# A change to a kernel

A Trainium2 kernel in raw Bass. Each change is traced through the code before it is run; then its result is given, and at the end why.

## The inputs

The reference program's inputs, by name, type and shape:

~~~text
x: float32 [32, 64, 128]
ctx_1024: float32 [32, 64, 128]
mask_Bx1xS2_ik1: int32 [32, 1, 64]
L0_xattn_Wq: float32 [128, 128]
L0_xattn_bq: float32 [128]
L0_xattn_Wk: float32 [128, 128]
L0_xattn_bk: float32 [128]
L0_xattn_Wv: float32 [128, 128]
L0_xattn_bv: float32 [128]
L0_xattn_Wo: float32 [128, 128]
L0_xattn_bo: float32 [128]
L0_ffn_wg: float32 [128, 8]
L0_ffn_w1: float32 [8, 128, 512]
L0_ffn_b1: float32 [8, 512]
L0_ffn_w2: float32 [8, 512, 128]
L0_ffn_b2: float32 [8, 128]
L1_xattn_Wq: float32 [128, 128]
L1_xattn_bq: float32 [128]
L1_xattn_Wk: float32 [128, 128]
L1_xattn_bk: float32 [128]
L1_xattn_Wv: float32 [128, 128]
L1_xattn_bv: float32 [128]
L1_xattn_Wo: float32 [128, 128]
L1_xattn_bo: float32 [128]
L1_xattn_g0: float32 [128]
L1_xattn_beta0: float32 [128]
L1_ffn_W: float32 [32, 128, 128]
L1_ffn_b: float32 [32, 128]
L1_ffn_ids: int32 [8]
L1_ffn_weights: float32 [8]
~~~

## The kernel

This version passes the check below. Parts that the changes do not touch are left out, as marked.

~~~python
from contextlib import ExitStack
import numpy as np
import concourse.bass as bass
from concourse import mybir
F32 = mybir.dt.float32
BF16 = mybir.dt.bfloat16
F16 = mybir.dt.float16
I32 = mybir.dt.int32
ALU = mybir.AluOpType
ACT = mybir.ActivationFunctionType
AX = mybir.AxisListType.X
P = 128
SEQS, LEN, D = 32, 64, 128
TOKENS = SEQS * LEN
TILES = TOKENS // P
PER = 2
GROUPS = TILES // PER
GC = PER * P
NSEQ = PER * P // LEN
TOPK = int(np.log(LEN))
PAD = 68
EXPERTS, HID = 8, 512
HC = HID // P
CAP = -(-2 * TOKENS // EXPERTS)
SLOTS = EXPERTS * CAP
SC = CAP // P
CHUNKS = EXPERTS * SC
PAIRS = 2 * TILES
MARKS = (6, 13, 19)
ACT_FROM, POOL_FROM = 19, 27
STEP = CAP + P
TO_P = 1.5 * 2.0 ** 23 * P
WARM_UP = 13
AHEAD = 5
ADAPTERS, PICKS = 32, 8
EPS = 1e-5
GATE_EPS = 1e-9
SCALE = float(1.0 / np.sqrt(np.float32(D)))
SENTINEL = -3e38
CHOSEN = 3e38
MASKED = -1e9
FOREIGN = -1e30
def dft_constants():
    t = np.arange(LEN)
    fwd = np.zeros((P, 2, 2, 32))
    c1 = np.zeros((2, 2, 32, 2, LEN))
    c2 = np.zeros((2, 2, 32, 2, LEN))
    for b in range(2):
        rows = slice(b * LEN, (b + 1) * LEN)
        for k in range(32):
            cos, sin = np.cos(2 * np.pi * k * t / LEN), np.sin(2 * np.pi * k * t / LEN)
            last = np.cos(np.pi * t)
            fwd[rows, 0, b, k] = cos
            fwd[rows, 1, b, k] = sin if k else last
            w = (2.0 if k else 1.0) / LEN
            c1[0, b, k, b] = w * cos
            c1[1, b, k, b] = w * (cos if k else last)
            if k:
                c2[0, b, k, b] = w * sin
                c2[1, b, k, b] = -w * sin
    return fwd.reshape(P, P), c1.reshape(P, P), c2.reshape(P, P)
def constants():
    fwd, c1, c2 = dft_constants()
    before = np.triu(np.ones((P, P)), 1)
# ... lines 65 to 69 left out
    small[:, 48:64] = 1 + np.arange(P)[:, None] + P * np.arange(TILES)[None, :]
    small[:, 64:96] = (STEP * np.arange(EXPERTS)[:, None] + P * np.arange(SC)[None, :]).reshape(1, CHUNKS)
    seg = np.ones((P, EXPERTS, 2 * TILES))
    seg[:, :, 0] = 0.0
# ... lines 74 to 76 left out
def build(nc, x, ctx, mask, Wq0, bq0, Wk0, bk0, Wv0, bv0, Wo0, bo0, wg, w1, b1, w2, b2,
          Wq1, bq1, Wk1, bk1, Wv1, bv1, Wo1, bo1, g0, beta0, WA, bA, ids, weights, consts, out):
    es = ExitStack()
    with es:
        def sb(name, shape, dt=F32):
            return es.enter_context(nc.sbuf_tensor(name, shape, dt))
        def pb(name):
            return es.enter_context(nc.psum_tensor(name, [P, 512], F32))
        def sem(name):
            return es.enter_context(nc.semaphore(name))
        xbuf = nc.dram_tensor("expert_rows_in", [1 + TOKENS, D], F32, kind="Internal").ap()
        ybuf = nc.dram_tensor("expert_rows_out", [SLOTS, D], F32, kind="Internal").ap()
        cst = sb("cst", [P, 8 * P + EXPERTS * 2 * TILES])
        ident = cst[:, 0:128]
        fwd = cst[:, 128:256]
        c1 = cst[:, 256:384]
        c2 = cst[:, 384:512]
        before = cst[:, 512:640]
# ... lines 95 to 121 left out
        before16 = sb("before16", [P, P], BF16)
        ones16 = sb("ones16", [P, P], BF16)
        st1 = sb("st1", [P, TILES, 6])
        mv1 = sb("mv1", [P, TILES, 2])
# ... lines 126 to 156 left out
        first = sb("first", [P, 2, TILES])
# ... lines 158 to 177 left out
        w1_g = sb("w1_g", [P, HID])
        xr_g = sb("xr_g", [P, 2, SC, D])
        xrT_g = sb("xrT_g", [P, CAP])
# ... lines 181 to 233 left out
        bank = [pb(f"bank{i}") for i in range(8)]
# ... lines 235 to 314 left out
        s_kv_ev = sem("s_kv_ev")
# ... lines 316 to 323 left out
        s_wrep = sem("s_wrep")
        s_xrT = sem("s_xrT")
        s_xrT_ev = sem("s_xrT_ev")
        s_w1c = sem("s_w1c")
        s_f1 = sem("s_f1")
        s_gelu = sem("s_gelu")
        s_f2 = sem("s_f2")
        s_y = sem("s_y")
        s_y_out = sem("s_y_out")
        s_var3 = sem("s_var3")
        s_rstd3_ok = sem("s_rstd3_ok")
        s_x2 = sem("s_x2")
        s_x2T = sem("s_x2T")
        s_x2T_ev = sem("s_x2T_ev")
        s_off2 = sem("s_off2")
        s_x2b_ev = sem("s_x2b_ev")
        s_scr = sem("s_scr")
        s_scr_read = sem("s_scr_read")
        s_scr_max = sem("s_scr_max")
        s_p_ok = sem("s_p_ok")
        s_pT = sem("s_pT")
        s_pT_ev = sem("s_pT_ev")
        s_pv = sem("s_pv")
        s_squared = sem("s_squared")
        s_x3 = sem("s_x3")
        s_x3T = sem("s_x3T")
        s_x3T_ev = sem("s_x3T_ev")
        s_off3 = sem("s_off3")
        s_x3b_ev = sem("s_x3b_ev")
        s_ad = sem("s_ad")
        s_fin = sem("s_fin")
        s_out_done = [sem(f"s_out_done{i}") for i in range(2)]
        s_xr_in = [sem(f"s_xr_in{i}") for i in range(2)]
        g_in = [sem(f"s_gather{i}") for i in range(AHEAD + 1)]
        def tiles(t, g):
            return t[:, bass.ds(PER * g, PER), :]
        def tokens_of(ap):
            return ap.rearrange("(t b) l d -> (b l) t d", b=2)
        block = es.enter_context(nc.Block())
        LAST = GROUPS - 1
        PARTS = (slice(0, 4), slice(4, 8), slice(8, 16))
        def sweep(step, lag):
            for j in range(GROUPS + lag):
                step(j, j)
        def out_bank(k):
            return 6 if k < GROUPS else 0
        def on(k, lag):
            return lag <= k <= LAST + lag
        @block.sync
        def _(sp):
            xv, cv = tokens_of(x), tokens_of(ctx)
            sp.dma_start(x_all[:, 0:4], xv[:, 0:4]).then_inc(s_x_in0, 16)
            sp.dma_start(cst[:], consts).then_inc(s_c_in, 16)
            sp.dma_start(ctx_all[:, 0:4], cv[:, 0:4]).then_inc(s_ctx_in0, 16)
            for w, dst in ((Wv0, wv0k0[:, 0:D]), (Wk0, wv0k0[:, D:2 * D]), (Wq0, wq0[:]), (Wo0, wo0[:])):
                sp.dma_start(dst, w).then_inc(s_w0_in, 16)
            sp.dma_start(x_all[:, 4:8], xv[:, 4:8]).then_inc(s_x_in1, 16)
            sp.dma_start(x_all[:, 8:16], xv[:, 8:16]).then_inc(s_x_in2, 16)
            sp.dma_start(ctx_all[:, 4:16], cv[:, 4:16]).then_inc(s_ctx_in1, 16)
            sp.dma_start(bv0_c[:], bv0.unsqueeze(1)).then_inc(s_bv0_in, 16)
            sp.dma_start(vo_b[:], bo0.partition_broadcast(P)).then_inc(s_bv0_in, 16)
            for w, dst in ((Wq1, wq1), (Wk1, wk1), (Wv1, wv1), (Wo1, wo1)):
                sp.dma_start(dst[:], w).then_inc(s_l1w_in, 16)
            sp.dma_start(rows36[0:32, :], b1.rearrange("e (c h) -> (e c) h", c=HC)).then_inc(s_rows_in, 16)
            for i, b in enumerate((bq1, bk1, bv1, bo1)):
                sp.dma_start(rows36[32 + i:33 + i, :], b.unsqueeze(0)).then_inc(s_rows_in, 16)
            sp.dma_start(wg_s[:], wg).then_inc(s_wg_in, 16)
            sp.dma_start(ids_b[:], ids.partition_broadcast(P)).then_inc(s_ad_in, 16)
            sp.dma_start(w_b[:], weights.partition_broadcast(P)).then_inc(s_ad_in, 16)
            sp.dma_start(ids_c[:], ids.unsqueeze(1)).then_inc(s_ad_in, 16)
            sp.dma_start(w_c[:], weights.unsqueeze(1)).then_inc(s_ad_in, 16)
            sp.dma_start(w1_all[:], w1.rearrange("e d h -> d e h")).then_inc(s_w1_in, 16)
            sp.wait_ge(s_pset, 7)
            sp.dma_start(xbuf[0:1, :], zeros[:]).then_inc(s_zf_out, 16)
            sp.dma_start(w2_all[:], w2.rearrange("e (c h) d -> h e c d", c=HC)).then_inc(s_w2_in, 16)
            sp.dma_start(b2_b[:].rearrange("p e d -> p (e d)"),
                         b2.rearrange("e d -> (e d)").partition_broadcast(P)).then_inc(s_b2_in, 16)
# ... lines 401 to 406 left out
            with sp.Fori(0, EXPERTS) as e:
                sp.wait_ge(s_y, e + 1)
                sp.dma_start(ybuf[bass.ds(e * CAP, CAP), :].rearrange("(c p) d -> p c d", c=SC), y_g[:]
                             ).then_inc(s_y_out, 16)
            ov = tokens_of(out)
# ... lines 412 to 420 left out
        def _(pool):
            pool.memset(biasf[:], 0.0).then_inc(s_pset, 1)
            pool.memset(ones16[:], 1.0).then_inc(s_pset, 1)
            pool.memset(bias3[:], 0.0).then_inc(s_pset, 1)
            pool.wait_ge(s_pset, 1)
# ... lines 426 to 431 left out
            def deviation(part):
                cols = PARTS[part]
                pool.wait_ge(s_var1, part + 1)
                pool.tensor_tensor(rstd1[:, cols], ve1[:, cols], neghalf[:, cols], ALU.pow).then_inc(s_rstd1, 1)
            deviation(0)
            deviation(1)
            def step(j, k):
                if k == 1:
                    deviation(2)
                if on(k, 2):
# ... lines 442 to 444 left out
                    pool.tensor_tensor(tiles(x_all, j - 2), tiles(x_all, j - 2),
                                       vo_b[:].unsqueeze(1).to_broadcast([P, PER, D]), ALU.add).then_inc(s_xb, 1)
                if on(k, 3):
                    pool.wait_ge(s_var2, j - 2)
                    cols = bass.ds(PER * (j - 3), PER)
                    pool.tensor_tensor(rstd2[:, cols], ve2[:, cols], neghalf[:, 0:PER], ALU.pow).then_inc(s_rstd2_ok, 1)
                    pool.wait_ge(s_rstd2_ok, j - 2)
                    if k > 3:
                        pool.wait_ge(s_xh2_out, 16 * (j - 3))
                    for t in range(PER):
                        i = PER * (j - 3) + t
                        last = pool.tensor_scalar(xh2_g[:, t, :], x1_all[:, i, :], mv2[:, i, 0:1], rstd2[:, i:i + 1],
                                                  ALU.subtract, ALU.mult)
                    last.then_inc(s_xh2, 1)
                if 3 <= k < 6:
                    if k == 3:
                        pool.wait_ge(s_ad_in, 64)
                        pool.wait_ge(s_aidx, 1)
                        pool.indirect_dma_start(out=b_sel[0:PICKS, :], out_offset=None, in_=bA,
                                                in_offset=bass.IndirectOffsetOnAxis(ap=ids_c[:], axis=0)
                                                ).then_inc(s_abg, 16)
                    for i in range(3 * (k - 3), min(3 * (k - 3) + 3, PICKS)):
                        pool.indirect_dma_start(out=a_rows[:, i, :], out_offset=None,
                                                in_=WA.rearrange("a o d -> (a o) d"),
                                                in_offset=bass.IndirectOffsetOnAxis(ap=a_idx[:, i:i + 1], axis=0)
                                                ).then_inc(s_ag, 16)
            sweep(step, 3)
            pool.wait_ge(s_place, 1)
            for i in range(POOL_FROM, PAIRS):
                pool.tensor_scalar(hot_place[:, i, :], minus_count[:], minus_place[:, i // TILES, i % TILES:i % TILES + 1],
                                   row_id[:, i % TILES:i % TILES + 1], ALU.is_equal, ALU.mult).then_inc(s_marked_pool, 1)
            pool.wait_ge(s_row_of, 1)
            pool.wait_ge(s_zf_out, 16)
            pool.wait_ge(s_xh2_out, 16 * GROUPS)
            for e in range(EXPERTS):
                if e > 1:
                    pool.wait_ge(s_xrT, e - 1)
                for c in range(SC):
                    pool.indirect_dma_start(out=xr_g[:, e % 2, c, :], out_offset=None, in_=xbuf,
                                            in_offset=bass.IndirectOffsetOnAxis(
                                                ap=row_of[:, e * SC + c:e * SC + c + 1], axis=0)
                                            ).then_inc(s_xr_in[e % 2], 16)
            pool.wait_ge(s_vec_in, 16)
            pool.wait_ge(s_y_out, 16 * EXPERTS)
            def gather(t):
                for k in range(2):
                    pool.indirect_dma_start(out=y_all[:, t, k, :], out_offset=None, in_=ybuf,
                                            in_offset=bass.IndirectOffsetOnAxis(
                                                ap=from_slot[:, k, t:t + 1], axis=0)
                                            ).then_inc(g_in[t % len(g_in)], 16)
            def step(j, k):
                if k < GROUPS + 3:
                    pool.wait_ge(s_var3, j + 1)
                    rows = slice(0 if k < GROUPS else 1 if k < GROUPS + 2 else 2,
                                 3 if k > 2 else 2 if k == 2 else 1)
                    pool.tensor_tensor(rstd3[:, rows, :], ve3[:, rows, :],
                                       neghalf[:, 0:3 * PER].rearrange("p (n t) -> p n t", n=3)[:, rows, :],
                                       ALU.pow).then_inc(s_rstd3_ok, 1)
                for t in range(PER * k + AHEAD, min(PER * k + AHEAD + PER, TILES)):
                    gather(t)
            for t in range(AHEAD):
                gather(t)
            for j in range(GROUPS + 3):
                step(j, j)
        @block.scalar
        def _(act):
            act.wait_ge(s_warm, 1)
            act.activation(warm[:, 0:1], warm[:, 1:2], ACT.Exp)
            act.wait_ge(s_pset, 1)
            for i, b in ((0, bq0), (1, bk0)):
                act.dma_start(biasf[0:65:32, i * D:(i + 1) * D], b.partition_broadcast(3)).then_inc(s_b0_in, 16)
            act.wait_ge(s_pset, 7)
            def normalise(j):
                for t in range(PER):
                    last = act.activation(xh_g[:, t, :], x_all[:, bass.ds(PER * j + t, 1), :].rearrange("p a d -> p (a d)"),
                                          ACT.Identity, bias=nmr1[:, bass.ds(PER * j + t, 1)],
                                          scale=rstd1[:, bass.ds(PER * j + t, 1)])
                last.then_inc(s_xh, 1)
            act.wait_ge(s_nmr1, 1)
            normalise(0)
            def turned_ctx(j):
                act.wait_ge(s_ctxT, j + 1)
                act.activation(tiles(kT_all, j), bank[1 + j % 2][:, 0:GC].rearrange("p (t k) -> p t k", t=PER),
                               ACT.Copy).then_inc(s_ctxT_ev, 1)
            def step(j, k):
                if on(k, 0):
                    act.wait_ge(s_dft, j + 1)
                    if k > 0:
                        act.wait_ge(s_proj, j)
                    act.activation(xcf_g[:].rearrange("p n t f -> p (n t f)"), bank[0][:, :], ACT.Copy
                                   ).then_inc(s_dft_ev, 1)
                if on(k, 2):
                    act.wait_ge(s_sT, j - 1)
                    if k > 2:
                        act.wait_ge(s_spec, j - 2)
                    act.activation(sT_g[:], bank[4][:, 0:GC], ACT.Copy).then_inc(s_sT_ev, 1)
                if on(k, 1):
                    act.wait_ge(s_corr, j)
                    if k > 1:
                        act.wait_ge(s_chosen, j - 1)
                    act.activation(corr_g[:, :, 0:LEN], bank[3][:, 0:GC].rearrange("p (s l) -> p s l", s=NSEQ),
                                   ACT.Copy).then_inc(s_corr_ev, 1)
                if k < LAST:
                    if k in (1, 3):
                        act.wait_ge(s_nmr1, 2 if k == 1 else 3)
                    normalise(j + 1)
                if on(k, 1):
                    act.wait_ge(s_maxed, j)
                    act.activation(exp_g[:], diff_g[:], ACT.Exp).then_inc(s_exped, 1)
                if on(k, 5):
                    act.wait_ge(s_logit, j - 4)
                    act.activation(tiles(lg_all, j - 5),
                                   bank[7][:, GC:GC + PER * EXPERTS].rearrange("p (t e) -> p t e", t=PER),
                                   ACT.Copy).then_inc(s_logit_ev, 1)
                if on(k, 0):
                    act.wait_ge(s_qv, j + 1)
# ... lines 561 to 563 left out
                    q, v = bank[2][:, 0:GC], bank[1][:, 0:GC]
                    act.activation(q_g[:, :, 0, :], q.rearrange("p (t d) -> p t d", t=PER), ACT.Copy)
                    act.activation(q_g[lo, :, 1, :], q[hi].rearrange("p (t d) -> p t d", t=PER), ACT.Copy)
                    act.activation(q_g[hi, :, 1, :], q[lo].rearrange("p (t d) -> p t d", t=PER), ACT.Copy
                                   ).then_inc(s_q_ev, 1)
                    act.wait_ge(s_proj, j + 1)
                    act.activation(v_all[:, bass.ds(PER * j, PER), 0, :], v.rearrange("p (t d) -> p t d", t=PER),
                                   ACT.Copy)
                    act.activation(v_all[lo, bass.ds(PER * j, PER), 1, :], v[hi].rearrange("p (t d) -> p t d", t=PER),
                                   ACT.Copy)
                    act.activation(v_all[hi, bass.ds(PER * j, PER), 1, :], v[lo].rearrange("p (t d) -> p t d", t=PER),
                                   ACT.Copy).then_inc(s_v_ev, 1)
                if k == 1:
                    act.wait_ge(s_wT, 1)
                    act.activation(wT_g[:].rearrange("p n d -> p (n d)"), bank[6][:, :], ACT.Copy).then_inc(s_wT_ev, 1)
                    act.wait_ge(s_cT, 1)
                    act.activation(cols36[:], bank[5][:, 0:36], ACT.Copy).then_inc(s_cT_ev, 1)
                    act.wait_ge(s_cT_ev, 1)
                    for i, c in enumerate((32, 34, 35)):
                        last = act.activation(spread[:, i, :], ident, ACT.Identity, bias=cols36[:, c:c + 1], scale=0.0)
                    last.then_inc(s_wT_ev, 1)
                if k == 2:
                    act.wait_ge(s_w2, 1)
                    act.activation(w2c[:].rearrange("p n d -> p (n d)"), bank[6][:, 0:3 * D], ACT.Copy)
                    act.activation(kb2[:], bank[6][:, 3 * D:3 * D + 2], ACT.Copy, scale=SCALE).then_inc(s_w2_ev, 1)
                if k == 3:
                    act.wait_ge(s_w3, 1)
                    act.activation(wvb[:].rearrange("p n d -> p (n d)"), bank[7][:, 0:2 * D], ACT.Copy)
                    act.activation(wgc[:], bank[7][:, GC:GC + EXPERTS], ACT.Copy).then_inc(s_wgc_ev, 1)
                if on(k, 4):
                    act.wait_ge(s_xT2, j - 3)
                    if k > 4:
                        act.wait_ge(s_logit, j - 4)
                    act.activation(xT2_g[:], bank[7][:, 0:GC], ACT.Copy).then_inc(s_xT2_ev, 1)
                if GROUPS <= k < GROUPS + GROUPS // PER:
                    for i in range(PER):
                        turned_ctx(PER * (k - GROUPS) + i)
            sweep(step, 5)
            def keys_values(j):
                act.wait_ge(s_kv, j + 1)
                kc = bank[2 + 3 * (j % 2)]
                act.activation(tiles(kT_all, j), kc[:, 0:GC].rearrange("p (t k) -> p t k", t=PER),
                               ACT.Identity, bias=kb2[:, 0:1], scale=SCALE)
                last = act.activation(tiles(penalty, j), kc[:, GC:2 * GC].rearrange("p (t k) -> p t k", t=PER),
                                      ACT.Identity, bias=kb2[:, 1:2], scale=SCALE)
                if j < 4:
                    last = act.activation(vw_all[:, PER * j:PER * j + PER, 0, :],
                                          bank[3 + j % 2][:, 0:GC].rearrange("p (t d) -> p t d", t=PER), ACT.Copy)
                last.then_inc(s_kv_ev, 1)
            for j in range(4):
                keys_values(j)
            act.wait_ge(s_place, 1)
            for i in range(ACT_FROM, POOL_FROM):
                last = act.activation(apart[:, i - ACT_FROM, :], minus_count[:], ACT.Square,
                                      bias=minus_place[:, i // TILES, i % TILES:i % TILES + 1], scale=-1.0)
            last.then_inc(s_apart, 1)
            act.wait_ge(s_apart, 1)
            for i in range(ACT_FROM, POOL_FROM):
                last = act.activation(hot_place[:, i, :], apart[:, i - ACT_FROM, :], ACT.Relu,
                                      bias=row_id[:, i % TILES:i % TILES + 1], scale=minus_id[:, i % TILES:i % TILES + 1])
            last.then_inc(s_marked_act, 1)
            for j in range(4, 6):
                keys_values(j)
            act.wait_ge(s_lg_exp, 1)
            act.activation(e_lg[:], spread_lg[:], ACT.Exp).then_inc(s_lg_exp, 1)
            act.activation(warm[:, 0:1], warm[:, 1:2], ACT.Gelu)
            for j in range(6, GROUPS):
                keys_values(j)
            def evict_rows(e, first=False):
                act.wait_ge(s_xrT, e + 1)
                if not first:
                    act.wait_ge(s_f1, HC * e)
                act.activation(xrT_g[:], bank[5][:, :], ACT.Copy).then_inc(s_xrT_ev, 1)
            def gelu(e, first=False):
                for c in range(HC):
                    act.wait_ge(s_f1, HC * e + c + 1)
                    if not first:
                        act.wait_ge(s_f2, e)
                    act.activation(h_g[:, c, :], bank[1 + c][:, :], ACT.Gelu,
                                   bias=cols36[:, bass.ds(HC * e + c, 1)]).then_inc(s_gelu, 1)
            evict_rows(0, first=True)
            gelu(0, first=True)
            evict_rows(1)
            with act.Fori(1, EXPERTS - 1) as e:
                gelu(e)
                evict_rows(e + 1)
            gelu(EXPERTS - 1)
            act.wait_ge(s_aT, 1)
            act.activation(a_mat[:], bank[0][:, 128:256], ACT.Copy).then_inc(s_aT_ev, 1)
            def step(j, k):
                if on(k, 2):
                    act.wait_ge(s_pv, j - 1)
                    for t in range(PER):
                        last = act.activation(square_g[:, t, :], bank[4 + 2 * (k % 2)][:, 2 * t * D:(2 * t + 1) * D],
                                              ACT.Square, scale=float(D) ** -0.5,
                                              accum_out=squares[:, k % 2, t:t + 1])
                    last.then_inc(s_squared, 1)
                if on(k, 0):
                    act.wait_ge(s_x2T, j + 1)
                    if k > 0:
                        act.wait_ge(s_scr, j)
                    act.activation(x2T_g[:], bank[0][:, 0:GC], ACT.Copy).then_inc(s_x2T_ev, 1)
                    act.wait_ge(s_off2, j + 1)
                    act.activation(tiles(x2b_all, j), bank[2][:, 0:GC].rearrange("p (t d) -> p t d", t=PER),
                                   ACT.Copy).then_inc(s_x2b_ev, 1)
                if on(k, 3):
                    act.wait_ge(s_x3T, j - 2)
                    if k > 3:
                        act.wait_ge(s_ad, j - 3)
                    act.activation(x3T_g[:], bank[5][:, 0:GC], ACT.Copy).then_inc(s_x3T_ev, 1)
                if on(k, 1):
                    act.wait_ge(s_scr_max, j)
# ... lines 676 to 681 left out
                if on(k, 3):
# ... lines 683 to 685 left out
                    act.activation(x3b_g[:, (k - 3) % 2], bank[2][:, 0:GC].rearrange("p (t d) -> p t d", t=PER),
                                   ACT.Copy).then_inc(s_x3b_ev, 1)
                if on(k, 1):
                    act.wait_ge(s_pT, j)
                    if k > 1:
                        act.wait_ge(s_pv, j - 1)
                    act.activation(pT_g[:], bank[1][:, 0:GC], ACT.Copy).then_inc(s_pT_ev, 1)
            act.activation(warm[:, 0:1], warm[:, 1:2], ACT.Exp)
            sweep(step, 3)
        @block.tensor
        def _(pe):
            pe.wait_ge(s_pset, 2)
            for i in range(WARM_UP):
                pe.matmul(bank[7][:, :].rearrange("p (a b) -> p a b", b=P), ones16[:],
                          ones16[:].unsqueeze(1).to_broadcast([P, 4, P]), start=True, stop=True)
            pe.wait_ge(s_c_in, 16)
            pe.wait_ge(s_w0_in, 64)
            pe.wait_ge(s_pset, 7)
            def turn_ctx(j):
                if j == 0:
                    pe.wait_ge(s_v_ev, GROUPS)
                elif j == 1:
                    pe.wait_ge(s_qk, GROUPS)
                else:
                    pe.wait_ge(s_ctxT_ev, j - 1)
                for t in range(PER):
                    last = pe.transpose(bank[1 + j % 2][:, t * P:(t + 1) * P], ctx_all[:, PER * j + t, :], ident)
                last.then_inc(s_ctxT, 1)
            def step(j, k):
                if on(k, 0):
                    pe.wait_ge(s_xh, j + 1)
                    if k in (0, 2):
                        pe.wait_ge(s_ctx_in0 if k == 0 else s_ctx_in1, 16)
                    if k > 0:
                        pe.wait_ge(s_dft_ev, j)
# ... lines 721 to 725 left out
                if on(k, 2):
# ... lines 727 to 729 left out
                    for t in range(PER):
                        last = pe.transpose(bank[4][:, t * P:(t + 1) * P],
                                            s_g[:, 2 * t:2 * t + 2, :].rearrange("p s l -> p (s l)"), ident)
                    last.then_inc(s_sT, 1)
                if on(k, 1):
# ... lines 735 to 766 left out
                if on(k, 0):
# ... lines 768 to 772 left out
                    pe.matmul(bank[2][:, :].rearrange("p (n t d) -> p n t d", n=2, t=PER), at_dc[:],
                              bias3[:, 0:2 * D].rearrange("p (n d) -> p n d", n=2).unsqueeze(2).to_broadcast(
                                  [P, 2, PER, D]), start=True, stop=False, skip_group_check=True)
                    for n, w in ((0, wq0[:]), (1, wv0k0[:, D:2 * D])):
                        for t in range(PER):
                            last = pe.matmul(bank[2][:, (PER * n + t) * D:(PER * n + t + 1) * D], xcf_g[:, n, t, :], w,
                                             start=False, stop=True, skip_group_check=True)
                    last.then_inc(s_qv, 1)
                    if k > 0:
# ... lines 782 to 789 left out
                if on(k, 4):
                    pe.wait_ge(s_x1, j - 3)
                    if k == 4:
                        pe.wait_ge(s_wgc_ev, 1)
                    else:
                        pe.wait_ge(s_logit_ev, j - 4)
                    for t in range(PER):
                        last = pe.transpose(bank[7][:, t * P:(t + 1) * P], x1_all[:, PER * (j - 4) + t, :], ident)
                    last.then_inc(s_xT2, 1)
                if on(k, 3):
# ... lines 800 to 809 left out
                if k == 1:
                    pe.wait_ge(s_l1w_in, 64)
                    for i, w in enumerate((wk1, wv1, wo1)):
                        pe.transpose(bank[6][:, i * D:(i + 1) * D], w[:], ident)
                    pe.matmul(bank[6][:, 3 * D:4 * D], wq1[:], centre, start=True, stop=True).then_inc(s_wT, 1)
                    pe.wait_ge(s_rows_in, 80)
                    pe.transpose(bank[5][:, 0:36], rows36[:], ident[0:36, 0:36]).then_inc(s_cT, 1)
                if k == 2:
                    pe.wait_ge(s_wT_ev, 2)
# ... lines 819 to 824 left out
                if k == 3:
                    pe.wait_ge(s_vo_ev, 1)
                    pe.matmul(bank[7][:, 0:D], wvT, woC, start=True, stop=True)
                    pe.matmul(bank[7][:, D:2 * D], spread[:, 1, :], woC, start=True, stop=False)
                    pe.matmul(bank[7][:, D:2 * D], spread[:, 2, :], centre, start=False, stop=True)
                    pe.wait_ge(s_wg_in, 16)
                    pe.matmul(bank[7][:, GC:GC + EXPERTS], centre, wg_s[:], start=True, stop=True).then_inc(s_w3, 1)
# ... lines 832 to 834 left out
            sweep(step, 5)
            pe.wait_ge(s_ctxT_ev, GROUPS)
            pe.wait_ge(s_sv, GROUPS)
            pe.wait_ge(s_corr_ev, GROUPS)
            def keys_values(j):
                kc, vb = bank[2 + 3 * (j % 2)], bank[3 + j % 2]
                if j > 1:
                    pe.wait_ge(s_kv_ev, j - 1)
                if j > 5:
                    pe.wait_ge(s_vw_ev, j - 5)
                pe.matmul(kc[:, 0:GC], wqk, tiles(kT_all, j), start=True, stop=True)
                pe.matmul(kc[:, GC:2 * GC], wk_bq, tiles(kT_all, j), start=True, stop=True)
                for t in range(PER):
                    last = pe.matmul(vb[:, t * D:(t + 1) * D], kT_all[:, PER * j + t, :], wvo, start=True, stop=True)
                last.then_inc(s_kv, 1)
            for j in range(3):
                keys_values(j)
            pe.wait_ge(s_onehot, 1)
            pe.wait_ge(s_logit_ev, GROUPS)
            ranks = bank[7][:, 0:PAIRS * EXPERTS]
            pe.matmul(ranks, before16[:], hot[:].rearrange("p e k t -> p (e k t)"), start=True, stop=False)
            pe.matmul(ranks, ones16[:], running[:].rearrange("p e k t -> p (e k t)"),
                      start=False, stop=True).then_inc(s_counted, 1)
            for j in range(3, 6):
                keys_values(j)
            def table(pairs, begin=False, end=False):
                for i in pairs:
                    last = pe.matmul(bank[6][:, 0:CHUNKS], hot_place[:, i, :], hot_chunk[:, i, :],
                                     start=(begin and i == pairs[0]), stop=(end and i == pairs[-1]))
                return last
            pe.wait_ge(s_marked, 1)
            table(range(0, MARKS[0]), begin=True)
            pe.wait_ge(s_marked, 2)
            table(range(MARKS[0], MARKS[1]))
            pe.wait_ge(s_marked, 3)
            table(range(MARKS[1], MARKS[2]))
            pe.wait_ge(s_marked_act, 1)
            table(range(ACT_FROM, POOL_FROM))
            pe.wait_ge(s_marked_pool, PAIRS - POOL_FROM)
            table(range(POOL_FROM, PAIRS), end=True).then_inc(s_table, 1)
            for j in range(6, GROUPS):
                keys_values(j)
            def turn_rows(e, half, nth, first=False):
                pe.wait_ge(s_xr_in[half], 16 * SC * nth)
                if not first:
                    pe.wait_ge(s_xrT_ev, e)
                for c in range(SC):
                    last = pe.transpose(bank[5][:, c * P:(c + 1) * P], xr_g[:, half, c, :], ident)
                last.then_inc(s_xrT, 1)
            def expert(e, next_half=None, nth=None, first=False):
                pe.wait_ge(s_xrT_ev, e + 1)
                pe.wait_ge(s_w1c, e + 1)
                for c in range(HC):
                    if not first:
                        pe.wait_ge(s_gelu, HC * (e - 1) + c + 1)
                    pe.matmul(bank[1 + c][:, :], w1_g[:, c * P:(c + 1) * P], xrT_g[:], start=True, stop=True
                              ).then_inc(s_f1, 1)
                if nth is not None:
                    turn_rows(e + 1, next_half, nth)
                if not first:
                    pe.wait_ge(s_y, e)
                for c in range(HC):
                    pe.wait_ge(s_gelu, HC * e + c + 1)
                    for s in range(SC):
                        last = pe.matmul(bank[6][:, s * D:(s + 1) * D], h_g[:, c, s * P:(s + 1) * P],
                                         w2_all[:, bass.ds(e, 1), c, :].rearrange("p a d -> p (a d)"),
                                         start=(c == 0 and s == 0), stop=(c == HC - 1), skip_group_check=True)
                last.then_inc(s_f2, 1)
            pe.wait_ge(s_kv_ev, GROUPS)
            pe.wait_ge(s_vw_ev, GROUPS - 4)
            turn_rows(0, 0, 1, first=True)
            pe.wait_ge(s_w2_in, 16)
            expert(0, 1, 1, first=True)
            with pe.Fori(0, EXPERTS // 2 - 1) as i:
                expert(2 * i + 1, 0, i + 2)
                expert(2 * i + 2, 1, i + 2)
            pe.wait_ge(s_asum, 1)
            pe.wait_ge(s_wrep, 1)
            pe.wait_ge(s_abg, 16)
            pe.transpose(bank[0][:, 128:256], a_sum[:], ident).then_inc(s_aT, 1)
            expert(EXPERTS - 1)
            def step(j, k):
                if on(k, 0):
                    pe.wait_ge(s_x2, j + 1)
                    if k > 0:
                        pe.wait_ge(s_x2T_ev, j)
                    for t in range(PER):
                        last = pe.transpose(bank[0][:, t * P:(t + 1) * P], x1_all[:, PER * j + t, :], ident)
                    last.then_inc(s_x2T, 1)
                    both = bank[2][:, 0:GC].rearrange("p (t d) -> p t d", t=PER)
                    if k > 0:
                        pe.wait_ge(s_x2b_ev, j)
                    if k > 3:
                        pe.wait_ge(s_x3b_ev, j - 3)
                    pe.matmul(both, ident, tiles(x1_all, j), start=True, stop=False)
                    pe.matmul(both, at_all[:], bias3[:, 2 * D:3 * D].unsqueeze(1).to_broadcast([P, PER, D]),
                              start=False, stop=True).then_inc(s_off2, 1)
                    pe.wait_ge(s_x2T_ev, j + 1)
                    if k > 0:
                        pe.wait_ge(s_scr_read, j)
                    for t in range(PER):
                        last = pe.matmul(bank[7][:, t * P:(t + 1) * P], x2T_g[:, t * P:(t + 1) * P],
                                         kT_all[:, PER * j + t, :], start=True, stop=True)
                    last.then_inc(s_scr, 1)
                if on(k, 3):
# ... lines 940 to 942 left out
                    for t in range(PER):
                        last = pe.transpose(bank[5][:, t * P:(t + 1) * P], x_all[:, PER * (j - 3) + t, :], ident)
                    last.then_inc(s_x3T, 1)
                    both = bank[2][:, 0:GC].rearrange("p (t d) -> p t d", t=PER)
                    pe.wait_ge(s_x2b_ev, min(j + 1, GROUPS))
                    if k > GROUPS:
                        pe.wait_ge(s_x3b_ev, j - 3)
                    pe.matmul(both, ident, tiles(x_all, j - 3), start=True, stop=False)
                    pe.matmul(both, w_rep[:], b_sel[:].unsqueeze(1).to_broadcast([P, PER, D]),
                              start=False, stop=True).then_inc(s_off3, 1)
                if on(k, 1):
                    pe.wait_ge(s_p_ok, j)
                    if k > 1:
                        pe.wait_ge(s_pT_ev, j - 1)
                    for t in range(PER):
                        last = pe.transpose(bank[1][:, t * P:(t + 1) * P], p_g[:, t, :], ident)
                    last.then_inc(s_pT, 1)
                if on(k, 3):
# ... lines 961 to 981 left out
        def _(v):
# ... lines 983 to 991 left out
            def statistics(part):
                v.wait_ge((s_x_in0, s_x_in1, s_x_in2)[part], 16)
                v.nop(nofuse=True)
                cols = PARTS[part]
                for t in range(cols.start, cols.stop):
                    v.bn_stats(st1[:, t, :], x_all[:, t, :])
                v.drain()
                for t in range(cols.start, cols.stop):
                    v.bn_aggr(mv1[:, t, :], st1[:, t, :])
                v.drain()
                v.tensor_scalar(ve1[:, cols], mv1[:, cols, 1], EPS, None, ALU.add).then_inc(s_var1, 1)
            def mean_over_deviation(part):
                cols = PARTS[part]
                v.wait_ge(s_rstd1, part + 1)
                v.scalar_tensor_tensor(out=nmr1[:, cols], in0=mv1[:, cols, 0], scalar=-1.0, in1=rstd1[:, cols],
                                       op0=ALU.mult, op1=ALU.mult).then_inc(s_nmr1, 1)
            statistics(0)
            mean_over_deviation(0)
            def split_biases(half):
                cols = slice(0, 2 * D) if half == 0 else slice(2 * D, 3 * D)
                v.tensor_copy(bhi[:, cols], biasf[:, cols])
# ... lines 1013 to 1030 left out
            def rank_logits(j):
                v.wait_ge(s_logit_ev, j + 1)
                for t in range(PER):
                    v.max(ranked[:, PER * j + t, :], lg_all[:, PER * j + t, :])
            def step(j, k):
                def aggregate():
                    if on(k, 3):
                        v.wait_ge(s_inv, j - 2)
                        if k > 3:
                            v.wait_ge(s_outp, j - 3)
                        rs = rs_all[:, bass.ds(j - 3, 1), :].rearrange("p a s -> p (a s)").unsqueeze(2)
                        v.tensor_tensor(agg_g[:], bank[6][:, 0:GC].rearrange("p (s l) -> p s l", s=NSEQ),
                                        rs.to_broadcast([P, NSEQ, LEN]), ALU.mult).then_inc(s_agg, 1)
                if on(k, 1):
                    v.wait_ge(s_corr_ev, j)
# ... lines 1046 to 1052 left out
                    v.tensor_tensor(diff_g[:, :, LEN:LEN + TOPK], top[:, :, 0:TOPK],
                                    first.to_broadcast([P, NSEQ, TOPK]), ALU.subtract).then_inc(s_maxed, 1)
                aggregate()
                if on(k, 1):
# ... lines 1057 to 1096 left out
                if k == 0:
                    mean_over_deviation(1)
                    statistics(2)
                    v.wait_ge(s_bv0_in, 32)
                    v.tensor_scalar(bvo_rep[:], ident, 0.0, bv0_c[:], ALU.mult, ALU.add).then_inc(s_bv0_rep, 1)
                if k == 2:
                    v.wait_ge(s_ad_in, 64)
# ... lines 1104 to 1177 left out
            for j in range(4, GROUPS):
                v.wait_ge(s_kv, j + 1)
                v.tensor_copy(vw_all[:, PER * j:PER * j + PER, 0, :],
                              bank[3 + j % 2][:, 0:GC].rearrange("p (t d) -> p t d", t=PER)).then_inc(s_vw_ev, 1)
            def first_layer(e, first=False):
                if not first:
                    v.wait_ge(s_f1, HC * e)
                v.tensor_copy(w1_g[:], w1_all[:, bass.ds(e, 1), :].rearrange("p a h -> p (a h)")).then_inc(s_w1c, 1)
            v.wait_ge(s_w1_in, 16)
            first_layer(0, first=True)
# ... lines 1188 to 1199 left out
            def side_work(e):
# ... lines 1201 to 1239 left out
                if e == 5:
                    v.drain()
                    v.wait_ge(s_vec_in, 16)
                    v.tensor_tensor(vw_all[:, :, 1, :], vw_all[:, :, 0, :],
                                    g0_b[:].unsqueeze(1).to_broadcast([P, TILES, D]), ALU.mult).then_inc(s_masked, 1)
            v.wait_ge(s_b2_in, 16)
            def expert_out(e):
                v.wait_ge(s_f2, e + 1)
                if e > 0:
                    v.wait_ge(s_y_out, 16 * e)
                v.tensor_tensor(y_g[:], bank[6][:, :].rearrange("p (s d) -> p s d", s=SC),
                                b2_b[:, e:e + 1, :].to_broadcast([P, SC, D]), ALU.add).then_inc(s_y, 1)
            for e in range(EXPERTS):
                if e + 1 < EXPERTS:
# ... lines 1254 to 1329 left out
_INS = ["x", "ctx_1024", "mask_Bx1xS2_ik1", "L0_xattn_Wq", "L0_xattn_bq", "L0_xattn_Wk", "L0_xattn_bk",
# ... lines 1331 to 1334 left out
def kernel(**inputs):
# ... lines 1336 to 1340 left out
    for name, a in data:
        a = np.ascontiguousarray(a)
        arrays[f"in_{name}"] = a
        args.append(nc.dram_tensor(f"in_{name}", a.shape, mybir.dt.from_np(a.dtype), kind="ExternalInput").ap())
    args.append(nc.dram_tensor("out_0", (SEQS, LEN, D), F32, kind="ExternalOutput").ap())
# ... lines 1346 to 1349 left out
~~~

## The check

Each version is built for the chip and then run in the instruction-level simulator with its race detector on. The run must end, and the outputs must be finite and agree with the reference within bounds. A version can fail by a data race, a semaphore race, a deadlock, NaN or inf, wrong values, a read of memory that it has not written, or a refusal by the build. The simulator fills memory that was never written with NaN and refuses most reads of bytes that still belong to an earlier tile.

## Change 1, to the kernel above

~~~diff
--- before.py
+++ after.py
@@ -31,6 +31,8 @@
 STEP = CAP + P
 TO_P = 1.5 * 2.0 ** 23 * P
 WARM_UP = 13
+BUSY = 4
+HALF = CAP // 2
 AHEAD = 5
 ADAPTERS, PICKS = 32, 8
 EPS = 1e-5
@@ -353,6 +355,7 @@
         s_ad = sem("s_ad")
         s_fin = sem("s_fin")
         s_out_done = [sem(f"s_out_done{i}") for i in range(2)]
+        s_xr_first = [sem(f"s_xr_first{i}") for i in range(2)]
         s_xr_in = [sem(f"s_xr_in{i}") for i in range(2)]
         g_in = [sem(f"s_gather{i}") for i in range(AHEAD + 1)]
         def tiles(t, g):
@@ -478,12 +481,12 @@
             pool.wait_ge(s_xh2_out, 16 * GROUPS)
             for e in range(EXPERTS):
                 if e > 1:
-                    pool.wait_ge(s_xrT, e - 1)
+                    pool.wait_ge(s_xrT, e)
                 for c in range(SC):
                     pool.indirect_dma_start(out=xr_g[:, e % 2, c, :], out_offset=None, in_=xbuf,
                                             in_offset=bass.IndirectOffsetOnAxis(
                                                 ap=row_of[:, e * SC + c:e * SC + c + 1], axis=0)
-                                            ).then_inc(s_xr_in[e % 2], 16)
+                                            ).then_inc(s_xr_first[c // 2] if e == 0 else s_xr_in[e % 2], 16)
             pool.wait_ge(s_vec_in, 16)
             pool.wait_ge(s_y_out, 16 * EXPERTS)
             def gather(t):
@@ -629,10 +632,9 @@
             act.activation(warm[:, 0:1], warm[:, 1:2], ACT.Gelu)
             for j in range(6, GROUPS):
                 keys_values(j)
-            def evict_rows(e, first=False):
-                act.wait_ge(s_xrT, e + 1)
-                if not first:
-                    act.wait_ge(s_f1, HC * e)
+            def evict_rows(e):
+                act.wait_ge(s_xrT, e + 2)
+                act.wait_ge(s_f1, HC * e)
                 act.activation(xrT_g[:], bank[5][:, :], ACT.Copy).then_inc(s_xrT_ev, 1)
             def gelu(e, first=False):
                 for c in range(HC):
@@ -641,7 +643,10 @@
                         act.wait_ge(s_f2, e)
                     act.activation(h_g[:, c, :], bank[1 + c][:, :], ACT.Gelu,
                                    bias=cols36[:, bass.ds(HC * e + c, 1)]).then_inc(s_gelu, 1)
-            evict_rows(0, first=True)
+            for i in range(2):
+                act.wait_ge(s_xrT, i + 1)
+                act.activation(xrT_g[:, i * HALF:(i + 1) * HALF], bank[5 * i][:, 0:HALF], ACT.Copy
+                               ).then_inc(s_xrT_ev, 1)
             gelu(0, first=True)
             evict_rows(1)
             with act.Fori(1, EXPERTS - 1) as e:
@@ -862,10 +867,16 @@
                     last = pe.matmul(bank[6][:, 0:CHUNKS], hot_place[:, i, :], hot_chunk[:, i, :],
                                      start=(begin and i == pairs[0]), stop=(end and i == pairs[-1]))
                 return last
+            def busy():
+                for i in range(BUSY):
+                    pe.matmul(bank[1][:, :].rearrange("p (a b) -> p a b", b=P), ones16[:],
+                              ones16[:].unsqueeze(1).to_broadcast([P, 4, P]), start=True, stop=True)
             pe.wait_ge(s_marked, 1)
             table(range(0, MARKS[0]), begin=True)
+            busy()
             pe.wait_ge(s_marked, 2)
             table(range(MARKS[0], MARKS[1]))
+            busy()
             pe.wait_ge(s_marked, 3)
             table(range(MARKS[1], MARKS[2]))
             pe.wait_ge(s_marked_act, 1)
@@ -874,21 +885,32 @@
             table(range(POOL_FROM, PAIRS), end=True).then_inc(s_table, 1)
             for j in range(6, GROUPS):
                 keys_values(j)
-            def turn_rows(e, half, nth, first=False):
+            def turn_rows(e, half, nth):
                 pe.wait_ge(s_xr_in[half], 16 * SC * nth)
-                if not first:
-                    pe.wait_ge(s_xrT_ev, e)
+                pe.wait_ge(s_xrT_ev, e + 1)
                 for c in range(SC):
                     last = pe.transpose(bank[5][:, c * P:(c + 1) * P], xr_g[:, half, c, :], ident)
                 last.then_inc(s_xrT, 1)
+            def first_half_turned(i):
+                pe.wait_ge(s_xr_first[i], 16 * SC // 2)
+                for c in range(SC // 2):
+                    last = pe.transpose(bank[5 * i][:, c * P:(c + 1) * P], xr_g[:, 0, i * SC // 2 + c, :], ident)
+                last.then_inc(s_xrT, 1)
+            def first_half_layer(i):
+                pe.wait_ge(s_xrT_ev, i + 1)
+                for c in range(HC):
+                    last = pe.matmul(bank[1 + c][:, i * HALF:(i + 1) * HALF], w1_g[:, c * P:(c + 1) * P],
+                                     xrT_g[:, i * HALF:(i + 1) * HALF], start=True, stop=True)
+                    if i == 1:
+                        last.then_inc(s_f1, 1)
             def expert(e, next_half=None, nth=None, first=False):
-                pe.wait_ge(s_xrT_ev, e + 1)
-                pe.wait_ge(s_w1c, e + 1)
-                for c in range(HC):
-                    if not first:
+                if not first:
+                    pe.wait_ge(s_xrT_ev, e + 2)
+                    pe.wait_ge(s_w1c, e + 1)
+                    for c in range(HC):
                         pe.wait_ge(s_gelu, HC * (e - 1) + c + 1)
-                    pe.matmul(bank[1 + c][:, :], w1_g[:, c * P:(c + 1) * P], xrT_g[:], start=True, stop=True
-                              ).then_inc(s_f1, 1)
+                        pe.matmul(bank[1 + c][:, :], w1_g[:, c * P:(c + 1) * P], xrT_g[:], start=True, stop=True
+                                  ).then_inc(s_f1, 1)
                 if nth is not None:
                     turn_rows(e + 1, next_half, nth)
                 if not first:
@@ -900,13 +922,17 @@
                                          w2_all[:, bass.ds(e, 1), c, :].rearrange("p a d -> p (a d)"),
                                          start=(c == 0 and s == 0), stop=(c == HC - 1), skip_group_check=True)
                 last.then_inc(s_f2, 1)
+            first_half_turned(0)
             pe.wait_ge(s_kv_ev, GROUPS)
             pe.wait_ge(s_vw_ev, GROUPS - 4)
-            turn_rows(0, 0, 1, first=True)
+            pe.wait_ge(s_w1c, 1)
+            first_half_layer(0)
+            first_half_turned(1)
+            first_half_layer(1)
             pe.wait_ge(s_w2_in, 16)
             expert(0, 1, 1, first=True)
             with pe.Fori(0, EXPERTS // 2 - 1) as i:
-                expert(2 * i + 1, 0, i + 2)
+                expert(2 * i + 1, 0, i + 1)
                 expert(2 * i + 2, 1, i + 2)
             pe.wait_ge(s_asum, 1)
             pe.wait_ge(s_wrep, 1)
~~~

### Trace

1. Hunks in order.
- Constants: `BUSY = 4`, `HALF = CAP // 2`. With TOKENS = 2048 and EXPERTS = 8, CAP = 512, SC = 4, HC = 4, HALF = 256.
- Two semaphores `s_xr_first[0..1]`.
- Pool: the threshold on `s_xrT` becomes `e`, and expert 0's gathers increment `s_xr_first[c // 2]`.
- ACT: `evict_rows` waits `e + 2`, and expert 0 is evicted as two halves from `bank[5 * i]` (banks 0 and 5).
- PE: `busy()` writes bank 1 between `table` parts. `turn_rows` and `expert` change thresholds. `first_half_turned` and `first_half_layer` replace expert 0's first layer. The half-0 count becomes `i + 1`.

2. New counts of `s_xrT`. Each `first_half_turned` adds 1, so expert 0 leaves it at 2. `turn_rows(e)` for e = 1..7 then leaves e + 2, with a final value of 9. `s_xrT_ev` gets 2 from the halves and 1 per `evict_rows(e)`, so e + 2 after expert e, and 9 at the end.

3. Does Pool refill `xr_g[:, e % 2]` too early? Gather e needs expert e - 2 turned, which is `s_xrT` = (e - 2) + 2 = e. The code waits `e`. For e = 2 it needs 2, meaning both halves of expert 0. For e = 5 it needs 5, which is expert 3 turned. For e = 7 it needs 7, which is expert 5 turned. The thresholds are exact.

4. Do the gather semaphores count correctly? Chunks 0 and 1 raise `s_xr_first[0]` to 32, and 2 and 3 raise `s_xr_first[1]` to 32. The wait is `16 * SC // 2` = 32. The Trainium skill's DMA page warns that two DMAs sharing a semaphore make partial values meaningless; here each wait asks for the full total of everything that can be outstanding, so a partial sum cannot satisfy it.

Half 0 of `s_xr_in` now counts only experts 2, 4 and 6. `expert(2 * i + 1, 0, i + 1)` turns expert 2i + 2: i = 0 needs 64 (expert 2), i = 1 needs 128 (expert 4), i = 2 needs 192 (expert 6). Half 1 counts experts 1, 3, 5 and 7: `expert(0, 1, 1)` needs 64, then `i + 2` gives 128, 192 and 256. Could expert 4's increments help meet expert 2's wait? Its gather waits `s_xrT` >= 4, which PE raises only after expert 2's wait has passed.

5. Eviction and the reuse of `xrT_g`. ACT half i waits `s_xrT` >= i + 1 and reads `bank[5 * i][:, 0:HALF]`, the same 256 columns that the two transposes filled. Half 1 is written into columns 256:512 of `xrT_g` while PE may read columns 0:256: disjoint. `evict_rows(1)` waits `s_xrT` >= 3 and `s_f1` >= 4. `s_f1` is incremented only in `first_half_layer(1)`, four times. The half-0 matmuls come earlier on PE, and the TensorE page states that matmuls start and complete in program order, so 4 covers all readers of `xrT_g`. For e = 4 the waits are 6 and 16, which match the counts.

6. `turn_rows(e)` rewrites bank 5 after `s_xrT_ev` >= e + 1. For e = 1 that is 2, both halves evicted. For e = 4 it is 5, expert 3's eviction (3 + 2). `expert(e)` waits e + 2, its own eviction. The last, e = 7, waits 9, which the count reaches.

7. Is bank 0 free when `first_half_turned(0)` writes it, ahead of the `s_kv_ev` and `s_vw_ev` waits? Earlier users are the DFT and, through `out_bank`, the projection for k >= 8. The lines that read the projection out are left out. In the printed code PE's sweep waits `s_x1` >= j - 3, reaching 8 at k = 11, before transposing `x1_all`. A second path: the gathers follow `pool.wait_ge(s_xh2_out, 16 * GROUPS)`, whose chain runs through `s_var2` for every group, after x1 exists. Banks 2 to 5, still being drained by `keys_values`, are not touched by this call.

Later users of bank 0: `pe.transpose(bank[0][:, 128:256], a_sum[:], ident)` comes after PE has waited `s_xrT_ev` well above 1, so ACT's half-0 read is over.

8. Bank 5 in `first_half_turned(1)`: the last odd `keys_values` (j = 7) used kc = bank 5, and `s_kv_ev` >= 8 is waited before. `first_half_layer(0)` writes banks 1 to 4: banks 2, 3 and 4 are closed by `s_kv_ev` 8 and `s_vw_ev` 4, both waited just above. Each bank gets two one-matmul groups on disjoint columns. The second `start=True` clears bits over the bank, not data (the PSUM page), and nothing accumulates on half 0 afterwards, so its values stand.

9. `busy()` on bank 1: does an ACT read remain? Bank 1 was last read by `turned_ctx` for even j, and `pe.wait_ge(s_ctxT_ev, GROUPS)` precedes all of `keys_values`. No printed line reads bank 1 until `gelu(0)`, after `s_f1`. The open `table` group lives in bank 6; a start on bank 1 clears only bank 1's bits. The operands are those of the warm-up matmul, with `ones16` set before `s_pset` >= 2.

10. `w1_g`: PE waits `s_w1c` >= 1 before `first_half_layer(0)`. DVE reloads it for e = 1 after `s_f1` >= 4, the fourth increment being the final reader of expert 0. `gelu(0)` column c waits `s_f1` >= c + 1, from the matmul that completes bank 1 + c; PE's next writes go to other banks. `expert(1)` waits `s_gelu` >= c + 1 before overwriting.

11. Can the order hang? PE reaches `first_half_turned(0)` having issued `table` and every `keys_values`, so DVE can produce `s_row_of`, Pool can gather, and ACT can finish `keys_values(7)` without it. ACT half 0 needs `s_xrT` 1; PE's half-0 layer needs `s_xrT_ev` 1; PE turns half 1; ACT evicts; PE finishes the layer. ACT then runs `gelu(0)` and waits `s_xrT` 3, which PE's `turn_rows(1)` gives before PE needs `s_gelu`. The chain moves forward at each link.

12. Remaining uncertainty: left-out lines (`side_work`, sync lines 401 to 406) might wait on a renumbered semaphore; no printed one is stale. The riskiest new access is the early transpose into bank 0, closed by PE's `s_x1` wait reaching 8 and the gather chain through `s_xh2_out`. No fault was found, so the forecast is that the version passes.

Verdict before the run: it passes the check (chance of passing: 90 in 100).

### Result

The version passed the check. It also gave the right result on a Trainium2 chip.

## Why change 1 passed

A near version failed with a data race:

~~~text
PsumBankConflict: PSUM bank conflict (core 0): PE WRITE(bank5) and the earlier Activation READ(bank5) both use PSUM bank 5, partitions 0-31, and nothing orders them: the earlier instruction is Activation instruction #170 and engine PE is only synchronized with Activation instructions through #164.
Prior Instruction I-784 : ACT Activation out=[dt.float32@penalty_set+1792:[[2048, 128], [1, 256]]] in=[dt.float32@bank5_set+256:[[512, 128], [1, 256]], dt.float32@kb2_set+1:[[2, 128], [1, 1]], 0.0883883461356163, 0] func=ActivationFunctionType.Identity  update:S[s_kv_ev]++1
[cut]
~~~

From that version to this one:

~~~diff
--- before.py
+++ after.py
@@ -646,5 +646,5 @@
             for i in range(2):
                 act.wait_ge(s_xrT, i + 1)
-                act.activation(xrT_g[:, i * HALF:(i + 1) * HALF], bank[5 * (1 - i)][:, 0:HALF], ACT.Copy
+                act.activation(xrT_g[:, i * HALF:(i + 1) * HALF], bank[5 * i][:, 0:HALF], ACT.Copy
                                ).then_inc(s_xrT_ev, 1)
             gelu(0, first=True)
@@ -895,5 +895,5 @@
                 pe.wait_ge(s_xr_first[i], 16 * SC // 2)
                 for c in range(SC // 2):
-                    last = pe.transpose(bank[5 * (1 - i)][:, c * P:(c + 1) * P], xr_g[:, 0, i * SC // 2 + c, :], ident)
+                    last = pe.transpose(bank[5 * i][:, c * P:(c + 1) * P], xr_g[:, 0, i * SC // 2 + c, :], ident)
                 last.then_inc(s_xrT, 1)
             def first_half_layer(i):
~~~

The rule is in the message and the PSUM page: two engines must not access one PSUM bank and quadrant unordered. `first_half_turned(0)` is called before `pe.wait_ge(s_kv_ev, GROUPS)`, while ACT may still be reading out `keys_values`.

For j = 7, `kc = bank[2 + 3 * (j % 2)]` is bank 5. The near version picked `bank[5 * (1 - i)]`, so its early transposes wrote bank 5. The message names ACT reading `bank5_set+256` into `penalty_set+1792`; 1792 / 256 = 7, so this is the penalty copy of `keys_values(7)`, and PE had synchronized with ACT only through #164, not #170.

With `bank[5 * i]`, half 0 goes to bank 0, outside the banks 2 to 5 that `keys_values` uses. Half 1 takes bank 5 in `first_half_turned(1)`, which PE issues after `s_kv_ev` reaches 8. ACT's read index changes with it. Before the change, `turn_rows(0, 0, 1, first=True)` stood after that same wait, which protected bank 5.

Bank 0's own last projection readout is in left-out lines. The pass shows it is ordered in the simulator. The near version was not run on a chip.

The trace in hindsight. The forecast was right. Steps 7 and 8 decided it: "Banks 2 to 5 ... are not touched by this call", and j = 7 uses bank 5 with `s_kv_ev` >= 8 waited first.

Step 5 has one false phrase: "`s_f1` is incremented only in `first_half_layer(1)`". `expert(e)` for e = 1 to 7 also increments it, 28 times, for 32 in all. The first four do come from `first_half_layer(1)`, so the threshold 4 stands.

Step 7 rested partly on left-out lines: who reads bank 0's projection, and when. The simulator pass settles that doubt for the checker. The chip run gave a right result.

To carry over. When a write to a PSUM bank is moved ahead of the wait that used to precede it, list that bank's last readers on other engines, and check that the bank chosen for the early write has no reader that only the later wait covers.
